# A change to a kernel

A Trainium2 kernel in Tile. Each change is traced through the code before it is run; then its result is given, and at the end why.

## The inputs

The reference program's inputs, by name, type and shape:

~~~text
x: float32 [384, 1024]
src: int32 [6528]
dst: int32 [6528]
edge_type_5: int32 [6528]
L0_gnn_edge_type_weights: float32 [4]
L0_gnn_wq: float32 [1024, 1024]
L0_gnn_bq: float32 [1024]
L0_gnn_wk: float32 [1024, 1024]
L0_gnn_bk: float32 [1024]
L0_gnn_wv: float32 [1024, 1024]
L0_gnn_bv: float32 [1024]
L0_gnn_wiq: float32 [1024, 1024]
L0_gnn_biq: float32 [1024]
L0_gnn_wik: float32 [1024, 1024]
L0_gnn_bik: float32 [1024]
L0_gnn_wiv: float32 [1024, 1024]
L0_gnn_biv: float32 [1024]
L0_gnn_wo: float32 [1024, 1024]
L0_gnn_bo: float32 [1024]
~~~

## The kernel

This version passes the check below. Parts that the changes do not touch are left out, as marked.

~~~python
from contextlib import ExitStack
import concourse.bass as bass
import concourse.tile as tile
from concourse import mybir
from concourse.masks import make_identity
from concourse._compat import with_exitstack
F32 = mybir.dt.float32
F32R = mybir.dt.float32r
# ... lines 9 to 14 stand in the diff
AX = mybir.AxisListType
N, D, NT, KT, NP = 384, 1024, 3, 8, 8
E = 6528
EC = E // 128
# ... lines 19 to 21 left out
def gnn_kernel(ctx: ExitStack, tc: tile.TileContext, x, edges, erows, etw, wq, wk, wv, wiq, wik, wiv, wo,
               bcol, bo, out):
    nc = tc.nc
    const = ctx.enter_context(tc.tile_pool(name="const", bufs=1))
    big = ctx.enter_context(tc.tile_pool(name="big", bufs=1))
    wpool = ctx.enter_context(tc.tile_pool(name="wpool", bufs=4))
    work = ctx.enter_context(tc.tile_pool(name="work", bufs=2))
# ... lines 29 to 41 stand in the diff
    chunks += [("iv", k) for k in range(8)] + [("k", m) for m in range(8)]
    for p in range(8):
        chunks += [("iq", p), ("ik", p)]
    chunks += [("o", k) for k in range(8)]
    W = {"v": wv, "q": wq, "k": wk, "iq": wiq, "ik": wik, "iv": wiv, "o": wo}
    raw, whl = {}, {}
    NCH = len(chunks)
    def load(w):
        if w >= NCH:
            return
# ... lines 52 to 69 stand in the diff
                nc.vector.tensor_scalar(hi, raw[w], sc, None, op0=OP.mult)
            else:
                nc.scalar.activation(hi, raw[w], AF.Copy, scale=sc)
        elif dve:
            nc.vector.tensor_copy(hi, raw[w])
        else:
            nc.scalar.activation(hi, raw[w], AF.Copy)
    def split_lo(w, eng=None):
        if w < NCH:
# ... lines 79 to 108 stand in the diff
    xt = [xall[:, t * D:(t + 1) * D] for t in range(NT)]
    xn = [xall[:, (NT + t) * D:(NT + t + 1) * D] for t in range(NT)]
    ert = work.tile([128, N], F32, tag="e", name="er", bufs=EB)
    er = ert[:, :2 * EC].bitcast(I32)
    for t in range(NT):
        nc.sync.dma_start(xt[t], x[t * 128:(t + 1) * 128, :])
    nc.sync.dma_start(er, erows)
    load(0)
    ed = const.tile([128, 3 * EC], I32, name="ed")
    nc.sync.dma_start(ed, edges)
    load(1)
    bc = const.tile([128, 48], F32, name="bc")
    nc.sync.dma_start(bc, bcol)
    ew = const.tile([128, 4], F32, name="ew")
    nc.sync.dma_start(ew, etw.partition_broadcast(128))
    ident = const.tile([128, 128], F32, name="ident")
    make_identity(nc, ident)
    upper = const.tile([128, 128], F32, name="upper")
    small = const.tile([128, 48], F32, name="small")
    epsc, sq, dump = (small[:, c:c + 1] for c in range(3))
    w8, vmax = small[:, 4:16], small[:, 16:24]
# ... lines 130 to 137 stand in the diff
    key, cnt, val = (edge[:, c, :] for c in range(3))
    idx = edge[:, 3, :].bitcast(I32)
    tmpe = ed.bitcast(F32).rearrange("p (a c) -> p a c", a=3)
    tabs = [dram.tile([CELLS + 128, 1], F32, name=f"tab{g}") for g in range(NTAB)]
    ma = const.tile([128, NT, N], F32, name="ma")
    krow = dram.tile([EC, 128], F32, name="krow")
    zero = work.tile([128, N], F32, tag="e", name="zero", bufs=EB)
    mbt = {}
    def mask_consts():
        nc.gpsimd.memset(upper, 1.0)
        nc.gpsimd.memset(ones, 1.0)
        nc.gpsimd.affine_select(upper, upper, pattern=[[1, 128]], compare_op=OP.is_gt, fill=0.0, base=0,
                                channel_multiplier=-1)
        nc.gpsimd.iota(dump.bitcast(I32), pattern=[[0, 1]], base=CELLS, channel_multiplier=1)
# ... lines 152 to 182 left out
    kf = ert[:, :2 * EC]
# ... lines 184 to 189 left out
    PA = 6
# ... lines 191 to 194 left out
    def key_load(g, s):
        if s == 0:
            t = work.tile([128, 2, NT, N], F32, tag="pt", name="rows")
            krv[g] = t.rearrange("p a k n -> p (a k n)")
        c0, c1 = parts(g)[s]
        dst = krv[g][:, s * PA * 128:(s * PA + c1 - c0) * 128]
# ... lines 201 to 213 left out
    def mask_index(j0, j1):
        k, n, i, t0 = (a.rearrange("p (r j) -> p r j", r=NTAB)[:, :, j0:j1] for a in (key, cnt, idx, tmpe[:, 0, :]))
        nc.vector.scalar_tensor_tensor(t0, n, 2.0 * CELLS, k, op0=OP.mult, op1=OP.add)
        nc.vector.tensor_scalar(i, t0, w8[:, 8:9], None, op0=OP.min)
    def mask_scatter(i):
        c = sc_order[i]
        nc.gpsimd.indirect_dma_start(out=tabs[c // RNG],
                                     out_offset=bass.IndirectOffsetOnAxis(ap=idx[:, c:c + 1], axis=0),
                                     in_=val[:, c:c + 1], in_offset=None)
    def mask_load(g):
        assert nsc[0] == EC
        if g % 2 == 0:
            mbt["t"] = work.tile([128, 2, NT, N], F32, tag="pt", name="mbs")
        mbt[g] = mbt["t"][:, g % 2, :, :]
        nc.gpsimd.dma_start(mbt[g], tabs[g][:CELLS, :].rearrange("(j p m) o -> p j (m o)", p=128, m=N))
    def mask_select(g):
        nc.vector.copy_predicated(ma, mbt[g].bitcast(I32), mbt[g])
    hT = gtile("g1")
# ... lines 232 to 238 stand in the diff
        nc.vector.bn_aggr(lnt[:, 2 * t:2 * t + 2],
                          lnt[:, 30 + 12 * t:42 + 12 * t].rearrange("p (a b) -> p a b", a=2))
        if t < 2:
            nc.scalar.mul(negm[:, t:t + 1], lnt[:, 2 * t:2 * t + 1], -1.0)
    def ln_root():
        nc.scalar.activation(root, var, AF.Sqrt, bias=epsc, scale=0.25)
        nc.scalar.activation(vq, var, AF.Identity, bias=epsc, scale=0.25)
    def ln_rstd():
        nc.vector.reciprocal(inv, root)
        nc.vector.tensor_tensor(inv, inv, vq, OP.mult)
# ... lines 249 to 255 stand in the diff
    def ln_sub(t, c0, c1, eng):
        src, dst = xt[t][:, c0:c1], xn[t][:, c0:c1]
        if eng is nc.scalar:
            nc.scalar.activation(dst, src, AF.Identity, bias=negm[:, t:t + 1])
        elif eng is nc.gpsimd:
            nc.gpsimd.tensor_tensor(dst, src, lnt[:, 2 * t:2 * t + 1].to_broadcast([128, c1 - c0]), OP.subtract)
        else:
            nc.vector.tensor_scalar(dst, src, lnt[:, 2 * t:2 * t + 1], None, op0=OP.subtract)
# ... lines 264 to 270 stand in the diff
            pss.append(ps)
        return pss
    def ln_hi(t, half, ps, eng=None):
        hi = hT[:, 0, half * 4:half * 4 + 4, t * 128:(t + 1) * 128]
        if eng is None:
            nc.scalar.activation(hi, ps.rearrange("p (k n) -> p k n", k=4), AF.Relu)
        else:
            eng.tensor_scalar(hi, ps.rearrange("p (k n) -> p k n", k=4), 0.0, None, op0=OP.max)
    def ln_lo(t, half, ps):
        hi = hT[:, 0, half * 4:half * 4 + 4, t * 128:(t + 1) * 128]
        lo = hT[:, 1, half * 4:half * 4 + 4, t * 128:(t + 1) * 128]
        nc.vector.scalar_tensor_tensor(lo, ps.rearrange("p (k n) -> p k n", k=4), 0.0, hi.bitcast(F32),
# ... lines 283 to 304 left out
    load(2)
    load(3)
    for s in range(NTAB):
# ... lines 308 to 311 left out
    ln_sub(2, 0, 512, nc.vector)
    ln_sub(2, 512, D, nc.vector)
    p1 = ln_transpose(1)
    warm(WARM[2])
# ... lines 316 to 327 stand in the diff
    ln_root()
    ln_lo(0, 0, p0[0])
    ln_lo(1, 0, p1[0])
# ... lines 331 to 337 left out
    split(1, nc.gpsimd)
    split_hi(2)
    softplus_b()
    mask_keys()
    def mm3(ps, lhi, llo, rhi, rlo, first, last):
        nc.tensor.matmul(ps, lhi, rhi, start=first, stop=False)
        nc.tensor.matmul(ps, lhi, rlo, start=False, stop=False)
        nc.tensor.matmul(ps, llo, rhi, start=False, stop=last)
    def colmm(ps, w, src, k):
        hi, lo = whl[w]
        mm3(ps[:, :N], hi[:, k * 128:(k + 1) * 128], lo[:, k * 128:(k + 1) * 128],
            src[:, 0, k, :], src[:, 1, k, :], k == 0, k == KT - 1)
# ... lines 350 to 367 stand in the diff
            post.append(lambda: nc.vector.scalar_tensor_tensor(vT[:, 1, k, :], vF[:, k, :], u_v, vT[:, 0, k, :],
                                                               op0=OP.mult, op1=OP.subtract))
    w = 0
    pend, post = [], []
    def flush(last=False):
        while pend:
            pend.pop(0)()
        while last and post:
            post.pop(0)()
    def slot_head(w):
        if w > 0:
            split_hi(w + 2)
# ... lines 380 to 398 stand in the diff
            slot_head(w)
            ps = bank("g")
            if w == 0:
                al = (0, N)
                for a, b, ks, (n0, n1) in ((0, 0, range(KT), (0, 256)), (0, 0, range(KT), (256, N)),
                                           (1, 0, range(4), al), (0, 1, range(4), al), (1, 0, range(4, KT), al),
                                           (0, 1, range(4, KT), al)):
                    for k in ks:
                        nc.tensor.matmul(ps[:, n0:n1], whl[0][a][:, k * 128:(k + 1) * 128], src[:, b, k, n0:n1],
                                         start=(a == b == k == n0 == 0), stop=(b == 1 and k == KT - 1))
            else:
                for k in range(KT):
                    colmm(ps, w, src, k)
                    if w == 1 and k == 3:
                        ln_row()
                        flush()
                    if k == 6:
# ... lines 416 to 426 stand in the diff
    def extra_v(m):
        detect(m)
    def detect(s):
# ... lines 430 to 432 left out
        if s < NTAB:
            table_clear(s)
        if 3 <= s < 6:
            key_load(1, s - 3)
        if 9 <= s < 12:
            key_load(2, s - 9)
# ... lines 439 to 458 stand in the diff
            mask_detect(sc_order[i])
            if i + 1 == NTAB * JI[1]:
                mask_index(JI.pop(0), JI[0])
# ... lines 462 to 467 left out
    def scatters(n):
        for _ in range(n):
# ... lines 470 to 472 left out
    g2 = gtile("g2").rearrange("p a k n -> p (a k n)")
    vF = g2.bitcast(F32)[:, 0:KT * N].rearrange("p (k n) -> p k n", k=KT)
    vT = g2.bitcast(F16)[:, 2 * KT * N:].rearrange("p (a k n) -> p a k n", a=2, k=KT)
# ... lines 476 to 483 stand in the diff
        for t in range(NT):
            for h in range(2):
                mm3(accs[t * 2 + h], vT[:, 0, k, t * 128:(t + 1) * 128], vT[:, 1, k, t * 128:(t + 1) * 128],
                    hi[:, h * 512:(h + 1) * 512], lo[:, h * 512:(h + 1) * 512], k == 0, k == KT - 1)
        bounds(w)
        detects(2)
# ... lines 490 to 499 stand in the diff
        nc.vector.tensor_reduce(vmax[:, i:i + 1], accs[i], axis=AX.X, op=OP.max, apply_absolute_value=True)
    def v2_top():
        nc.vector.tensor_tensor(u_sum, u_v, u_iv, OP.mult)
        nc.vector.tensor_tensor(t_sum, t_v, t_iv, OP.mult)
        nc.vector.tensor_scalar(bias_ao, bc[:, 40:48], u_sum, None, op0=OP.mult)
        nc.vector.tensor_reduce(vmax[:, 6:7], bias_ao, axis=AX.X, op=OP.max, apply_absolute_value=True)
        nc.vector.tensor_reduce(t_v2, vmax[:, 0:7], axis=AX.X, op=OP.max)
    def v2_scale():
        ps = bank("g")
        nc.tensor.transpose(ps[:, :128], t_v2.to_broadcast([128, 128]), ident)
# ... lines 510 to 519 stand in the diff
    def extra_k(m):
# ... lines 521 to 815 stand in the diff
    import numpy as np
    import concourse.bacc as bacc
    from concourse.bass_utils import run_bass_kernel_spmd
    def rows(w):
        return np.ascontiguousarray(np.asarray(w).reshape(8, 128, 8, 128).transpose(0, 3, 2, 1)).reshape(8, 128, 1024)
    def cols(w):
        return np.ascontiguousarray(np.asarray(w).T).reshape(8, 128, 1024)
    ins = {
        "x": np.asarray(x),
        "edges": np.ascontiguousarray(np.concatenate(
            [np.asarray(a).reshape(EC, 128).T for a in (src, dst, edge_type_5)], axis=1)),
# ... lines 827 to 831 left out
        "bcol": np.ascontiguousarray(np.concatenate(
            [np.asarray(b).reshape(8, 128).T for b in (L0_gnn_bq, L0_gnn_bk, L0_gnn_bv, L0_gnn_biq, L0_gnn_bik, L0_gnn_biv)],
            axis=1)),
# ... lines 835 to 838 left out
    for name, a in ins.items():
        arrays[f"in_{name}_dram"] = a
        args.append(nc.dram_tensor(f"in_{name}_dram", a.shape, mybir.dt.from_np(a.dtype), kind="ExternalInput").ap())
    args.append(nc.dram_tensor("out_0_dram", (N, D), F32, kind="ExternalOutput").ap())
# ... lines 843 to 846 left out
~~~

## The check

Each version is built for the chip and then run in the instruction-level simulator with its race detector on. The run must end, and the outputs must be finite and agree with the reference within bounds. A version can fail by a data race, a semaphore race, a deadlock, NaN or inf, wrong values, a read of memory that it has not written, or a refusal by the build. The simulator fills memory that was never written with NaN and refuses most reads of bytes that still belong to an earlier tile. Tile gives a tile its slot at its first write; tiles of one tag take their slots in the order in which the code first writes them, while other ready work may be reordered; a deadlock over slots is found when the kernel is built.

## Change 1, to the kernel above

~~~diff
--- before.py
+++ after.py
@@ -9,6 +9,7 @@
 I32 = mybir.dt.int32
 F16 = mybir.dt.float16
 PSC = 32768.0
+LN_PSC = 10.397207708399179
 BF16 = mybir.dt.bfloat16
 AF = mybir.ActivationFunctionType
 OP = mybir.AluOpType
@@ -29,13 +30,20 @@
     psum = ctx.enter_context(tc.tile_pool(name="psum", bufs=2, space=bass.MemoryType.PSUM))
     dram = ctx.enter_context(tc.tile_pool(name="dram", bufs=1, space=bass.MemoryType.DRAM))
     ctx.enter_context(tc.manual_schedule())
+    ACT, DVE, POOL, SP = nc.scalar, nc.vector, nc.gpsimd, nc.sync
     EB = 6
     NTAB, RNG = 3, EC // 3
     JI = [0, 1, 3, 5, 8, 11, 14, RNG]
     WARM = (20, 6, 0)
+    PRE, RATE, RATE2, AVLAG = 11.3, 2.72, 2.72, 6
+    ON_POOL = {(j, 1) for j in range(24)}
+    SUMS = {w: 1 for w in range(5, 16)}
+    SUMS.update({w: 1 + w % 2 for w in range(16, 24)})
+    SUMS.update({w: 1 for w in range(24, 32)})
+    SUMS[24] = 2
     DETECTS = (0, 3, 6, 2, 2, 2, 4, 4, 4, 2, 2, 2, 2, 2, 2, 2)
     def bank(tag):
-        return psum.tile([128, 512], F32, tag=tag, name=tag, bufs={"g": 3, "a": 1}.get(tag, 2))
+        return psum.tile([128, 512], F32, tag=tag, name=tag, bufs={"g": 3, "a": 1, "s": 4}[tag])
     def gtile(tag):
         return big.tile([128, 2, KT, N], F32R, tag=tag, name=tag)
     chunks = [("v", m) for m in range(8)] + [("q", m) for m in range(8)]
@@ -52,18 +60,24 @@
         n, m = chunks[w]
         raw[w] = wpool.tile([128, D], F32, tag="raw", name="raw", bufs=4)
         nc.sync.dma_start(raw[w], W[n][m])
+    def scaled(w):
+        return w > 33 or w == 32
     def weight_scale(w):
-        return {"iv": u_iv, "o": u_o}.get(chunks[w][0])
-    def split_hi(w, dst=None, dve=False):
+        n = chunks[w][0]
+        if n in ("iq", "ik"):
+            return u_g[n[1]] if scaled(w) else None
+        return {"iv": u_iv, "o": u_o}.get(n)
+    def planes_of(w):
+        if chunks[w][0] not in ("iv", "o"):
+            whl[w] = [wpool.tile([128, D], F32R, tag="whl", name="whl", bufs=8) for _ in range(2)]
+        else:
+            t = wpool.tile([128, 2, D], F16, tag="whl", name="whl", bufs=8)
+            whl[w] = [t[:, 0, :], t[:, 1, :]]
+    def split_hi(w, dve=False):
         if w >= NCH:
             return
-        if dst is None:
-            t = wpool.tile([128, 2, D], F32R, tag="whl", name="whl", bufs=4)
-            dst = t.rearrange("p a n -> p (a n)")
+        planes_of(w)
         sc = weight_scale(w)
-        if sc is not None:
-            dst = dst.bitcast(F16)
-        whl[w] = dst[:, 0:D], dst[:, D:2 * D]
         hi = whl[w][0]
         if sc is not None:
             if dve:
@@ -79,30 +93,33 @@
             hi, lo = whl[w]
             sc = weight_scale(w)
             if sc is not None:
+                hi = hi.bitcast(F32) if chunks[w][0] in ("iq", "ik") else hi
                 nc.vector.scalar_tensor_tensor(lo, raw[w], sc, hi, op0=OP.mult, op1=OP.subtract)
             else:
                 (eng or nc.vector).tensor_tensor(lo, raw[w], hi.bitcast(F32), OP.subtract)
-    scan = big.tile([128, 3, D], F32, tag="g4", name="scan")
-    def scan_load(i):
-        if 0 <= i < 16:
-            nc.sync.dma_start(scan[:, i % 3, :], (wiv if i < 8 else wo)[i % 8])
-    def scan_sum(i):
-        if 0 <= i < 16:
-            x = scan[:, i % 3, :]
-            nc.scalar.activation(x, x, AF.Abs, accum_out=l1[:, 1 + i // 8, i % 8:i % 8 + 1])
-            if i % 8 == 7:
-                nc.scalar.activation(l1b[:, 1 + i // 8, :], l1[:, 1 + i // 8, :], AF.Copy)
+    scans = [("iv", m, 1) for m in range(8)] + [("iq", m, 2) for m in range(8)] + [("ik", m, 3) for m in range(8)]
+    scans += [("o", m, 4) for m in range(8)]
+    scan, nscan = [big.tile([128, 3, D], F32, tag="g5", name="scan")], [0, 0]
+    def scan_load(n):
+        for i in range(nscan[0], min(nscan[0] + n, nscan[1] + 3, 32)):
+            SP.dma_start(scan[0][:, i % 3, :], W[scans[i][0]][scans[i][1]])
+            nscan[0] = i + 1
+    def scan_sum(n):
+        for i in range(nscan[1], min(nscan[1] + n, nscan[0])):
+            x, (_, m, j) = scan[0][:, i % 3, :], scans[i]
+            ACT.activation(x, x, AF.Abs, accum_out=l1[:, j, m:m + 1])
+            nscan[1] = i + 1
     def power(t, u, src):
         nc.vector.tensor_reduce(t, src, axis=AX.X, op=OP.max)
         nc.vector.tensor_scalar(t.bitcast(I32), t.bitcast(I32), 0x7F800000, None, op0=OP.bitwise_and)
         nc.vector.tensor_scalar(t, t, 1.0e-30, 2.0 ** -14, op0=OP.max, op1=OP.mult)
         nc.vector.reciprocal(u, t)
-    def bound(i, t, u):
-        ps = bank("g")
-        nc.tensor.matmul(ps[:, 0:8], ones.to_broadcast([128, 128]), l1b[:, i, :], start=True, stop=True)
+    def bound(i, t, u, tag="g"):
+        ps = bank(tag)
+        nc.tensor.matmul(ps[:, 0:8], ones.to_broadcast([128, 128]), l1h[:, i, 0:8], start=True, stop=True)
         power(t, u, ps[:, 0:8])
-    def split(w, lo_eng=None, dst=None, hi_dve=False):
-        split_hi(w, dst, hi_dve)
+    def split(w, lo_eng=None):
+        split_hi(w)
         split_lo(w, lo_eng)
     G3 = gtile("g3")
     xall = G3.bitcast(F32).rearrange("p a k n -> p (a k n)")
@@ -130,8 +147,8 @@
     t_v, u_v, t_iv, u_iv, t_v2, u_v2, t_o, u_o, t_sum, u_sum, t_out = (small[:, c:c + 1] for c in range(24, 35))
     ones = small[:, 36:37].bitcast(BF16)[:, 0:1]
     bias_ao = small[:, 40:48]
-    l1 = const.tile([128, 3, 8], F32, name="l1")
-    l1b = const.tile([128, 3, 8], BF16, name="l1b")
+    l1 = const.tile([128, 5, 9], F32, name="l1")
+    l1h = l1.bitcast(BF16).rearrange("p a (c two) -> p a c two", two=2)[:, :, :, 1]
     nc.vector.memset(epsc, EPS / 4)
     nc.scalar.activation(sq, epsc, AF.Sqrt)
     edge = const.tile([128, 4, EC], F32, name="edge")
@@ -232,7 +249,7 @@
     lnt = work.tile([128, N], F32, tag="e", name="lnt", bufs=EB)
     var, negm, root, vq, inv, rstd = (lnt[:, c:c + NT] for c in (4, 8, 12, 16, 20, 24))
     var = lnt[:, 1:2 * NT:2]
-    rrow = work.tile([128, 2, N], F32R, tag="qs", name="rrow").bitcast(F32)[:, 0, :]
+    rrow = work.tile([128, N], F32, tag="rb", name="rrow", bufs=2)
     def ln_bn(t, h):
         nc.vector.bn_stats(lnt[:, 30 + 12 * t + 6 * h:36 + 12 * t + 6 * h], xt[t][:, h * 512:(h + 1) * 512])
     def ln_mean(t):
@@ -249,7 +266,7 @@
         nc.vector.tensor_tensor(root, root, inv, OP.add)
         nc.vector.reciprocal(rstd, root)
     def ln_row():
-        ps = bank("t")
+        ps = bank("s")
         for t in range(NT):
             nc.tensor.transpose(ps[:, t * 128:(t + 1) * 128], rstd[:, t:t + 1].to_broadcast([128, 128]), ident)
         nc.scalar.activation(rrow, ps[:, :N], AF.Copy)
@@ -264,7 +281,7 @@
     def ln_transpose(t):
         pss = []
         for half in range(2):
-            ps = bank("st"[half] if t < 2 else "ga"[half])
+            ps = bank("s" if t < 2 else "ga"[half])
             for j in range(4):
                 k = half * 4 + j
                 nc.tensor.transpose(ps[:, j * 128:(j + 1) * 128], xn[t][:, k * 128:(k + 1) * 128], ident)
@@ -316,12 +333,11 @@
     ln_hi(1, 0, p1[0])
     ln_hi(1, 1, p1[1])
     p2 = ln_transpose(2)
-    t0 = wpool.tile([128, 2, D], F32R, tag="whl", name="whl", bufs=4)
-    whl[0] = (t0[:, 0, :], t0[:, 1, :])
+    planes_of(0)
     for c in (slice(0, 512), slice(512, D)):
-        nc.scalar.activation(t0[:, 0, c], raw[0][:, c], AF.Copy)
+        ACT.activation(whl[0][0][:, c], raw[0][:, c], AF.Copy)
     for c in (slice(0, 512), slice(512, D)):
-        nc.gpsimd.tensor_tensor(t0[:, 1, c], raw[0][:, c], t0[:, 0, c].bitcast(F32), OP.subtract)
+        POOL.tensor_tensor(whl[0][1][:, c], raw[0][:, c], whl[0][0][:, c].bitcast(F32), OP.subtract)
     load(4)
     ln_hi(2, 0, p2[0], nc.vector)
     ln_hi(2, 1, p2[1])
@@ -350,18 +366,18 @@
     def evac(ps, hi, lo, bias):
         nc.scalar.activation(hi, ps[:, :N], AF.Identity, bias=bias)
         nc.vector.scalar_tensor_tensor(lo, ps[:, :N], bias, hi.bitcast(F32), op0=OP.add, op1=OP.subtract)
-    def evac_row(ps, hi, lo, bias):
+    def evac_row(ps, hi, lo, bias, then=None):
         f = work.tile([128, N], F32, tag="e", name="f", bufs=EB)
         nc.vector.tensor_tensor(f, ps[:, :N], rrow, OP.mult)
         nc.scalar.activation(hi, f, AF.Identity, bias=bias)
         post.append(lambda: nc.vector.scalar_tensor_tensor(lo, f, bias, hi.bitcast(F32), op0=OP.add, op1=OP.subtract))
+        if then:
+            post.extend(then)
     def evac_v(ps, m, bias):
         f = work.tile([128, N], F32, tag="e", name="f", bufs=EB)
         nc.vector.tensor_tensor(f, ps[:, :N], rrow, OP.mult)
         nc.scalar.activation(vF[:, m, :], f, AF.Identity, bias=bias)
         nc.scalar.activation(f, vF[:, m, :], AF.Abs, accum_out=l1[:, 0, m:m + 1])
-        if m == 7:
-            nc.scalar.activation(l1b[:, 0, :], l1[:, 0, :], AF.Copy)
     def v_planes(k):
         if 0 <= k < KT:
             nc.scalar.activation(vT[:, 0, k, :], vF[:, k, :], AF.Copy, scale=u_v)
@@ -380,19 +396,18 @@
         v_planes(w - 9)
         if w != 1:
             flush()
-        scan_sum(w - 5)
+        scan_sum(SUMS.get(w, 0))
         split_lo(w + 2)
         while post:
             post.pop(0)()
         load(w + 5)
-        scan_load(w - 3)
+        if w >= 3:
+            scan_load(3)
     def bounds(w):
         if w == 8:
             bound(0, t_v, u_v)
         if w == 13:
             bound(1, t_iv, u_iv)
-        if w == 21:
-            bound(2, t_o, u_o)
     def proj(src, dst, bidx, extra=None):
         nonlocal w
         for m in range(8):
@@ -416,11 +431,17 @@
                         bounds(w)
                     if w == 26 and k == 3:
                         v2_scale()
+                    if w == 25 and k == 3:
+                        x_turn("q")
+                    if w == 26 and k == 6:
+                        g_scale("q")
             if dst is None:
                 pend.append(lambda ps=ps, m=m: evac_v(ps, m, bc[:, bidx * 8 + m:bidx * 8 + m + 1]))
             else:
                 pend.append(lambda ps=ps, m=m: evac_row(ps, dst[:, 0, m, :], dst[:, 1, m, :],
-                                                        bc[:, bidx * 8 + m:bidx * 8 + m + 1]))
+                                                        bc[:, bidx * 8 + m:bidx * 8 + m + 1],
+                                                        [lambda: x_max("k", m, dst)] + [lambda: x_top("k")] * (m == 7)
+                                                        if bidx == 1 else None))
             if extra:
                 extra(m)
             w += 1
@@ -439,20 +460,6 @@
         detects(DETECTS[s])
         if s >= 3:
             scatters(2)
-        residual(s - 8)
-    res = big.tile([128, NT, D], F32, tag="g5", name="res")
-    xb = [res[:, t, :] for t in range(NT)]
-    bob = {}
-    def residual(k):
-        if k == 0:
-            t = work.tile([128, 2, 2, N], F32R, tag="ks", name="bot")
-            bob["b"] = t.bitcast(F32).rearrange("p a k n -> p (a k n)")[:, 0:D]
-            nc.sync.dma_start(bob["b"], bo.partition_broadcast(128))
-        if 1 <= k < 4:
-            nc.sync.dma_start(xb[k - 1], x[(k - 1) * 128:k * 128, :])
-    def residual_add(i):
-        y = res[:, i // 2, i % 2 * 512:i % 2 * 512 + 512]
-        nc.gpsimd.tensor_tensor(y, y, bob["b"][:, i % 2 * 512:i % 2 * 512 + 512], OP.add)
     nde = [0]
     def detects(n):
         for i in range(nde[0], min(EC, nde[0] + n)):
@@ -476,8 +483,47 @@
     proj(hT, None, 2, extra_v)
     qT = gtile("g3")
     proj(hT, qT, 0, extra_q)
-    vhl = big.tile([128, NT, 2 * NP, 2, 64], F16, tag="g4", name="vhl")
-    accs = [bank("ststag"[i]) for i in range(6)]
+    cols = const.tile([128, 64], F32, name="cols")
+    ncol = [0]
+    def col(n=1):
+        c = ncol[0]
+        ncol[0] += n
+        return cols[:, c:c + n]
+    GI = {"q": 2, "k": 3}
+    amax, top, t_g, u_g = ({n: col(w) for n in "qk"} for w in (8, 1, 1, 1))
+    ba = {n: col(8) for n in "qk"}
+    cc, nscale, smx, jk8 = col(), col(), col(), col(8)
+    SMALL = 2.0 ** -10
+    def x_max(n, k, src):
+        DVE.tensor_reduce(amax[n][:, k:k + 1], src[:, 0, k, :].bitcast(F32), axis=AX.X, op=OP.max,
+                          apply_absolute_value=True)
+    def x_top(n):
+        DVE.tensor_reduce(top[n], amax[n], axis=AX.X, op=OP.max)
+    def x_turn(n):
+        ps = bank("s")
+        nc.tensor.transpose(ps[:, :128], top[n].to_broadcast([128, 128]), ident)
+        DVE.tensor_reduce(top[n], ps[:, :128], axis=AX.X, op=OP.max)
+    def bias_sums():
+        for n in "qk":
+            b = bc[:, 24:32] if n == "q" else bc[:, 32:40]
+            ACT.activation(jk8, b, AF.Abs, accum_out=l1[:, GI[n], 8:9])
+    def g_scale(n):
+        ps = bank("s")
+        nc.tensor.matmul(ps[:, 0:9], ones.to_broadcast([128, 128]), l1h[:, GI[n], :], start=True, stop=True)
+        DVE.tensor_reduce(smx, ps[:, 0:8], axis=AX.X, op=OP.max)
+        DVE.scalar_tensor_tensor(smx, smx, top[n], ps[:, 8:9], op0=OP.mult, op1=OP.add)
+        DVE.tensor_scalar(t_g[n].bitcast(I32), smx.bitcast(I32), 0x7F800000, None, op0=OP.bitwise_and)
+        DVE.tensor_scalar(t_g[n], t_g[n], SMALL, 2.0 ** -14, op0=OP.max, op1=OP.mult)
+        DVE.reciprocal(u_g[n], t_g[n])
+        DVE.tensor_scalar(ba[n], bc[:, 24:32] if n == "q" else bc[:, 32:40], u_g[n], None, op0=OP.mult)
+    def common_scale():
+        DVE.tensor_tensor(cc, u_g["q"], u_g["k"], OP.mult)
+        DVE.reciprocal(nscale, cc)
+        DVE.tensor_scalar(nscale, nscale, -0.125, None, op0=OP.mult)
+    def mask_scale(j):
+        DVE.tensor_scalar(ma[:, j, :], ma[:, j, :], cc, -3.0e38, op0=OP.mult, op1=OP.max)
+    vhl = {}
+    accs = [bank("ssssag"[i]) for i in range(6)]
     for k in range(8):
         slot_head(w)
         hi, lo = whl[w]
@@ -490,10 +536,10 @@
         scatters(2)
         if k == 0:
             mask_base()
+        x_max("q", k, qT)
         w += 1
     def v2_early():
-        t = work.tile([128, 2, N], F32R, tag="nat", name="tv", bufs=2)
-        tv = t.bitcast(F32).rearrange("p a n -> p (a n)")[:, :512]
+        tv = work.tile([128, 512], F32, tag="tv", name="tv", bufs=1)
         nc.scalar.activation(tv, accs[5], AF.Copy)
         accs[5] = tv
     def v2_max(i):
@@ -510,10 +556,9 @@
         power(t_v2, u_v2, ps[:, :128])
         nc.vector.tensor_scalar(bias_ao, bias_ao, u_v2, 0.5, op0=OP.mult, op1=OP.mult)
         nc.vector.scalar_tensor_tensor(t_out, t_v2, 2.0, t_sum, op0=OP.mult, op1=OP.mult)
-        nc.vector.tensor_tensor(t_out, t_out, t_o, OP.mult)
     def v2_evac(i):
         t, h = divmod(i, 2)
-        hi, lo = (vhl[:, t, h * 8:h * 8 + 8, s, :] for s in range(2))
+        hi, lo = (vhl["t"][:, t, h * 8:h * 8 + 8, s, :] for s in range(2))
         a = accs[i].rearrange("p (a b) -> p a b", a=8)
         nc.scalar.activation(hi, a, AF.Copy, scale=u_v2)
         post.append(lambda: nc.vector.scalar_tensor_tensor(lo, a, u_v2, hi, op0=OP.mult, op1=OP.subtract))
@@ -521,295 +566,263 @@
         if m == 0:
             pend.extend((lambda i=i: v2_max(i)) for i in (3, 4))
             pend.append(v2_top)
+        if m == 2:
+            vhl["t"] = big.tile([128, NT, 2 * NP, 2, 64], F16, tag="g4", name="vhl")
         if 2 <= m < 5:
             pend.extend((lambda i=i: v2_evac(i)) for i in ((5, 0), (1, 2), (3, 4))[m - 2])
         scatters(2)
         if m >= 5:
             mask_load(m - 5)
-        if m >= 2:
-            residual_add(m - 2)
     v2_early()
     for i in (5, 0, 1, 2):
         v2_max(i)
     kT = gtile("g2")
+    x_top("q")
+    bias_sums()
     proj(hT, kT, 1, extra_k)
     flush(True)
-    ao = gtile("g1").bitcast(F16).rearrange("p a k n -> p (a k n)")[:, :2 * KT * N]
-    ao = ao.rearrange("p (a k n) -> p a k n", a=2, k=KT)
-    issues = []
-    stacks = {}
-    gps = {}
-    def qk_done(w):
-        n, p = chunks[w]
-        q2 = nc.scalar if p == 0 else nc.sync
-        nat = work.tile([128, 2, N], F32R, tag="nat", name="nat", bufs=2)
-        evac(gps[w], nat[:, 0, :], nat[:, 1, :], bc[:, (3 if n == "iq" else 4) * 8 + p:(3 if n == "iq" else 4) * 8 + p + 1])
-        nf = nat.bitcast(F32)
-        if n == "iq":
-            qs = work.tile([128, 2, N], F32R, tag="qs", name="qs")
-            qf = qs.bitcast(F32)
-            copies = [(nc.sync, qf[0:64, 0, :], nf[0:64, 0, :]), (q2, qf[64:128, 0, :], nf[0:64, 1, :]),
-                      (nc.sync, qf[0:64, 1, :], nf[64:128, 1, :]), (q2, qf[64:128, 1, :], nf[64:128, 0, :])]
-            stacks["q", p] = qs
-        else:
-            ks = work.tile([128, 2, 2, N], F32R, tag="ks", name="ks")
-            kf = ks.bitcast(F32)
-            copies = [(q2 if r else nc.sync, kf[r * 64:(r + 1) * 64, o, :, :], nf[o * 64:(o + 1) * 64, :, :])
-                      for o in range(2) for r in range(2)]
-            stacks["k", p] = ks
-        for q, a, b in copies:
-            issue = lambda q=q, a=a, b=b: q.dma_start(a, b)
-            if q is nc.scalar:
-                issues.append(issue)
-            else:
-                issue()
-    tasks, later = [], []
-    def run_later():
-        todo = later[:]
-        later.clear()
-        for f in todo:
-            f()
-    def run_tasks():
-        while tasks:
-            tasks.pop(0)()
-    def qk_head(w):
-        if pendq:
-            pendq.pop(0)()
-        if 0 < w - W0 < NTAB:
-            mask_select(w - W0)
-        split_hi(w + 2)
-        while issues:
-            issues.pop(0)()
-        eng = nc.gpsimd if (w + 2) % 2 == PAR else None
-        if w + 2 >= WO:
-            later.append(lambda: later.append(lambda: split_lo(w + 2)))
-        elif eng is None and now[0] >= 0:
-            later.append(lambda: split_lo(w + 2))
-        else:
-            split_lo(w + 2, eng)
-        load(w + 5)
-        if w == W0:
-            mask_select(0)
-    def fill_qk():
-        nonlocal w
-        for p in range(8):
-            for n in ("iq", "ik"):
-                tasks.append(lambda w=w: qk_head(w))
-                if now[0] < 0:
-                    run_tasks()
-                gps[w] = bank("g")
-                src = qT if n == "iq" else kT
-                for k in range(KT):
-                    colmm(gps[w], w, src, k)
-                    yield 3
-                pendq.append(lambda w=w: qk_done(w))
-                w += 1
-        tasks.append(lambda: pendq.pop(0)())
-    pendq = []
-    W0 = 32
-    WO = NCH - 8
-    DT = (0,)
-    PRE, RATE, RATE_O, RATE_E = 84, 7.9, 8, 8
-    WSTEPS = (35, 37, 41, 44, 47, 51)
-    PAR, ODVE = 1, ()
-    otile = {}
-    oacc = {}
-    KH = 4
-    def wo_prep(k):
-        dst = None
-        if k == 4:
-            otile[0] = gtile("g3").rearrange("p a k n -> p (a k n)")
-        if 4 <= k < 7:
-            g, b = otile[0], (k - 4) * 2048
-            dst = g[:, b:b + 2048]
-        split_hi(WO + k, dst, k in ODVE)
-        later.append(lambda: later.append(lambda: split_lo(WO + k)))
-        load(WO + k + 3)
-    def omm(t, h, k, c=(0, 512)):
-        hi, lo = (a[:, h * 512 + c[0]:h * 512 + c[1]] for a in whl[WO + k])
-        mm3(oacc[t, h][:, c[0]:c[1]], ao[:, 0, k, t * 128:(t + 1) * 128], ao[:, 1, k, t * 128:(t + 1) * 128],
-            hi, lo, k in (0, KH), k in (KH - 1, KT - 1))
-    OT = [(0, 0), (0, 1), (1, 0), (1, 1), (2, 0), (2, 1)]
-    OREADY = 18
-    now = [-1]
-    wready = [0, 0] + [99] * 6
-    def ysum(a, c=(0, 512)):
-        t, h = OT[a]
-        y = xb[t][:, h * 512 + c[0]:h * 512 + c[1]]
-        nc.vector.scalar_tensor_tensor(y, oacc[t, h][:, c[0]:c[1]], t_out, y, op0=OP.mult, op1=OP.add)
-        return y
-    ysums = []
-    def flush_y(n=6):
-        for _ in range(min(n, len(ysums))):
-            ysum(ysums.pop(0))
-    def fill_o():
-        first = [(a, k) for c in (0, 2) for a in range(3) for k in (c, c + 1)]
-        first += [(a, k) for a in range(3, 6) for k in range(KH)]
-        for a, k in first:
-            while now[0] < wready[k] or now[0] < 6 * k + OREADY:
-                yield 0
-            if k == 0:
-                oacc[OT[a]] = bank("g")
-            omm(*OT[a], k)
-            if k == KH - 1:
-                ysums.append(a)
-            yield 4
-        bank_step = (0, 0, 0, 49, 50)
-        todo = [(a, k) for k in range(KH, 7) for a in (0, 1, 3, 4, 2)]
-        while todo:
-            ready = [q for q in todo if now[0] >= max(6 * q[1] + OREADY, wready[q[1]], bank_step[q[0]])]
-            if not ready:
-                yield 0
-                continue
-            a, k = ready[0]
-            todo.remove(ready[0])
-            if k == KH:
-                oacc[OT[a]] = bank("gggss"[a])
-            omm(*OT[a], k)
-            yield 4
-    st_ps, es, sts, tps, avs, aof = {}, {}, {}, {}, {}, {}
-    S = 48
-    def do_S(i):
-        h, t = divmod(i, 3)
-        p, o = divmod(h, 2)
-        qs, ks = stacks["q", p], stacks["k", p]
-        ps = st_ps[i] = bank("s")
-        for s in range(2):
-            nc.tensor.matmul(ps[:, :N], qs[:, o, t * 128:(t + 1) * 128], ks[:, o, s, :], start=(s == 0), stop=(s == 1))
-    def do_ttr(i):
-        t = i % 3
-        e = es[i] = work.tile([128, N], F32, tag="e", name="e", bufs=EB)
-        s = sts[i] = work.tile([128, 4], F32, tag="s", name="s", bufs=10)
-        nc.vector.tensor_tensor_reduce(e, st_ps.pop(i)[:, :N], ma[:, t, :], -0.125, 3.0e38, OP.add, OP.min, s[:, 0:1])
-    def do_exp(i):
-        s = sts[i]
-        nc.scalar.activation(es[i], es[i], AF.Exp, bias=s[:, 0:1], scale=-1.0, accum_out=s[:, 1:2])
-    ptv, plv = [], []
+    g1 = gtile("g1").rearrange("p a k n -> p (a k n)")
+    aoT = g1.bitcast(F16)[:, :2 * KT * N].rearrange("p (a k n) -> p a k n", a=2, k=KT)
+    res = g1.bitcast(F32)[:, KT * N:].rearrange("p (a n) -> p a n", a=NT)
+    xb = [res[:, t, :] for t in range(NT)]
+    bob = scan[0][:, 2, :]
+    W0, WO, J = w, NCH - 8, 24
+    qk2, gps, oacc, ptv = {}, {}, {}, []
+    sps, es, sts, pls, avs, sums, rb = {}, {}, {}, {}, {}, {}, {}
+    rrd = dram.tile([8, 2 * N], F32, name="rrd")
+    TERMS = ((0, 0), (1, 0), (0, 1))
+    OT = [(0, 0, 512), (0, 512, D), (1, 0, 512), (1, 512, D), (2, 0, 512), (2, 512, 768), (2, 768, D)]
+    tasks = {}
+    def task(name, eng, dur, fn, deps=(), lag=0.2):
+        tasks[name] = (eng, dur, fn, [d for d in deps if d in tasks], lag)
     def pt_setup():
         for _ in range(2):
-            f = work.tile([128, 2, NT, N], F32, tag="pt", name="pt").rearrange("p a k n -> p (a k n)").bitcast(F16)
+            f = work.tile([128, 2 * NT * N], F32, tag="pt", name="pt").bitcast(F16)
             ptv.extend(f[:, j * 6 * N:(j + 1) * 6 * N].rearrange("p (c n) -> p c n", c=6) for j in range(2))
-        f = ptv.pop()
-        plv.extend(f[:, 2 * j:2 * j + 2, :] for j in range(3))
-    def do_norm(i):
-        s = sts[i]
-        nc.vector.reciprocal(s[:, 2:3], s[:, 1:2])
-        if i % 3 in DT:
-            nc.vector.tensor_scalar(s[:, 2:3], s[:, 2:3], PSC, None, op0=OP.mult)
+    def chunk_mm(c, k):
+        if k == 0:
+            gps[c] = bank("g")
+        colmm(gps[c], c, qT if chunks[c][0] == "iq" else kT, k)
+    def qk_hi(c):
+        n, p = chunks[c]
+        g = n[1]
+        t = qk2[g, p] = work.tile([128, 2, N], F16, tag=g + "2", name=g + "2", bufs=3)
+        if scaled(c):
+            ACT.activation(t[:, 0, :], gps[c][:, :N], AF.Identity, bias=ba[g][:, p:p + 1])
         else:
-            nc.gpsimd.tensor_tensor(es[i], es[i], s[:, 2:3].to_broadcast([128, N]), OP.mult)
-    planes = {}
-    def do_high(i):
-        planes[i] = plv[i // 3 % 3]
-        nc.scalar.activation(planes[i][:, 0, :], es[i], AF.Copy, scale=sts[i][:, 2:3])
-    def do_low(i):
-        pl = planes[i]
-        nc.vector.scalar_tensor_tensor(pl[:, 1, :], es.pop(i), sts[i][:, 2:3], pl[:, 0, :], op0=OP.mult, op1=OP.subtract)
-    def do_turn(i):
-        h, t = divmod(i, 3)
-        nc.sync.dma_start_transpose(ptv[h % 3][:, :, t * 128:(t + 1) * 128],
-                                    planes.pop(i).rearrange("p a n -> p (a n)"))
-    def turn_mm(i):
-        ps = tps[i] = bank("t")
-        for k in range(3):
-            nc.tensor.transpose(ps[:, k * 128:(k + 1) * 128], es[i][:, k * 128:(k + 1) * 128], ident)
-    def do_pt(i):
-        h, t = divmod(i, 3)
-        pt = ptv[h % 3]
-        hi, lo = (pt[:, s * 3:s * 3 + 3, t * 128:(t + 1) * 128] for s in range(2))
-        pv = tps.pop(i)[:, :N].rearrange("p (k n) -> p k n", k=3)
-        nc.scalar.activation(hi, pv, AF.Copy, scale=PSC)
-        later.append(lambda: nc.vector.scalar_tensor_tensor(lo, pv, PSC, hi, op0=OP.mult, op1=OP.subtract))
-    TERMS = ((0, 0), (1, 0), (0, 1))
-    def av_mm(p):
+            f = fq[c] = work.tile([128, N], F32, tag="f", name="f", bufs=2)
+            ACT.activation(f, gps[c][:, :N], AF.Identity, bias=ba[g][:, p:p + 1], scale=u_g[g])
+            ACT.activation(t[:, 0, :], f, AF.Copy)
+    fq = {}
+    def qk_lo(c):
+        n, p = chunks[c]
+        t = qk2[n[1], p]
+        ps = gps.pop(c)
+        if scaled(c):
+            DVE.scalar_tensor_tensor(t[:, 1, :], ps[:, :N], ba[n[1]][:, p:p + 1], t[:, 0, :],
+                                     op0=OP.add, op1=OP.subtract)
+        else:
+            DVE.tensor_tensor(t[:, 1, :], fq[c], t[:, 0, :], OP.subtract)
+    def do_S(j):
+        p, t = divmod(j, 3)
+        q, k = qk2["q", p], qk2["k", p]
+        sps[j] = [bank("s"), bank("s")]
+        for i, (a, b) in enumerate(((0, 0), (0, 1), (1, 0))):
+            for o in range(2):
+                r = slice(o * 64, o * 64 + 64)
+                nc.tensor.matmul(sps[j][o][:, :N], q[r, a, t * 128:(t + 1) * 128], k[r, b, :],
+                                 start=(i == 0), stop=(i == 2))
+    def do_ttr(j, o):
+        if o == 0:
+            sts[j] = work.tile([128, 2], F32, tag="st", name="st", bufs=5)
+            es[j] = {}
+            if j % 3 == 0:
+                sums[j // 3] = work.tile([128, 12], F32, tag="sm", name="sm", bufs=3)
+        es[j][o] = work.tile([128, N], F32, tag="e", name="e", bufs=EB)
+        DVE.tensor_tensor_reduce(es[j][o], sps[j][o][:, :N], ma[:, j % 3, :], nscale, 3.0e38, OP.add, OP.min,
+                                 sts[j][:, o:o + 1])
+        if o == 1:
+            DVE.tensor_scalar(sts[j], sts[j], LN_PSC, None, op0=OP.add)
+    def do_exp(j, o):
+        p, t = divmod(j, 3)
+        c = 3 * o + t
+        ACT.activation(es[j][o], es[j][o], AF.Exp, bias=sts[j][:, o:o + 1], scale=-1.0, accum_out=sums[p][:, c:c + 1])
+    def do_hi(j, o):
+        pls[j, o] = work.tile([128, 2, N], F16, tag="pp", name="pp", bufs=PB)
+        ACT.activation(pls[j, o][:, 0, :], es[j][o], AF.Copy)
+    def do_lo(j, o, eng):
+        eng.tensor_tensor(pls[j, o][:, 1, :], es[j][o], pls[j, o][:, 0, :], OP.subtract)
+    def do_turn(j, o):
+        p, t = divmod(j, 3)
+        SP.dma_start_transpose(ptv[(2 * p + o) % 4][:, :, t * 128:(t + 1) * 128],
+                               pls.pop((j, o)).rearrange("p a n -> p (a n)"))
+    def do_row(p):
+        SP.dma_start(rrd[p].rearrange("(c p) -> p c", p=128), sums[p][:, 6:12])
+        t = rb[p] = work.tile([128, N], F32, tag="rb", name="rb", bufs=2)
+        for o in range(2):
+            SP.dma_start(t[o * 64:o * 64 + 64, :], rrd[p, o * N:(o + 1) * N].partition_broadcast(64))
+    def do_av(p):
         ps = avs[p] = bank("a")
         for k in range(3):
             for j, (sv, sp) in enumerate(TERMS):
                 for o in range(2):
                     h = 2 * p + o
-                    nc.tensor.matmul(ps[o * 64:o * 64 + 64, :N], vhl[:, k, h, sv, :], ptv[h % 3][:, 3 * sp + k, :],
+                    nc.tensor.matmul(ps[o * 64:o * 64 + 64, :N], vhl["t"][:, k, h, sv, :], ptv[h % 4][:, 3 * sp + k, :],
                                      start=(k == 0 and j == 0), stop=(k == 2 and j == 2))
-    def do_ao(p):
-        f = aof[p] = work.tile([128, N], F32, tag="aof", name="aof")
-        nc.scalar.activation(f, avs.pop(p)[:, :N], AF.Identity, scale=0.5 / PSC, bias=bias_ao[:, p:p + 1])
-    def do_aos(p):
-        nc.scalar.activation(ao[:, 0, p, :], aof[p], AF.Copy)
-        nc.gpsimd.tensor_tensor(ao[:, 1, p, :], aof[p], ao[:, 0, p, :], OP.subtract)
-    gens = [fill_qk(), fill_o()]
-    credit = [0.0]
-    def fill(n):
-        credit[0] += n
-        while credit[0] > 0 and gens:
-            try:
-                c = next(gens[0])
-            except StopIteration:
-                gens.pop(0)
+    def ao_f(p):
+        DVE.scalar_tensor_tensor(rb[p], avs.pop(p)[:, :N], 0.5, rb[p], op0=OP.mult, op1=OP.mult)
+    def ao_hi(p):
+        ACT.activation(aoT[:, 0, p, :], rb[p], AF.Identity, bias=bias_ao[:, p:p + 1])
+    def ao_lo(p):
+        DVE.scalar_tensor_tensor(aoT[:, 1, p, :], rb.pop(p), bias_ao[:, p:p + 1], aoT[:, 0, p, :],
+                                 op0=OP.add, op1=OP.subtract)
+    def omm(a, k):
+        t, c0, c1 = OT[a]
+        if k == 0:
+            oacc[a] = bank("g" if a < 3 else "s")
+        hh, ll = (z[:, c0:c1] for z in whl[WO + k])
+        mm3(oacc[a][:, :c1 - c0], aoT[:, 0, k, t * 128:(t + 1) * 128], aoT[:, 1, k, t * 128:(t + 1) * 128],
+            hh, ll, k == 0, k == KT - 1)
+    def finish(a):
+        t, c0, c1 = OT[a]
+        y = xb[t][:, c0:c1]
+        DVE.scalar_tensor_tensor(y, oacc[a][:, :c1 - c0], t_out, y, op0=OP.mult, op1=OP.add)
+        SP.dma_start(out[t * 128:(t + 1) * 128, c0:c1], y)
+    def residual(i):
+        t, h = divmod(i, 2)
+        c = slice(h * 512, h * 512 + 512)
+        POOL.tensor_tensor(xb[t][:, c], xb[t][:, c], bob[:, c], OP.add)
+    def out_bound():
+        bound(4, t_o, u_o, "a")
+        DVE.tensor_tensor(t_out, t_out, t_o, OP.mult)
+    def k_scale():
+        g_scale("k")
+        common_scale()
+    PB = 6
+    freed, tiles = {}, []
+    for c in range(W0 - 4, NCH):
+        tiles += [c] * (1 if c >= WO else 2)
+    for c in range(W0, NCH):
+        i = tiles.index(c) + (c < WO) - 8
+        freed[c] = tiles[i] if i >= 0 else -1
+    def planes_tasks(c):
+        if c >= W0 + 5:
+            task(("load", c), "SP", 0.1, lambda: load(c), [("lo", c - 4), ("load", c - 1)], 3.5)
+        if c >= W0 + 2:
+            task(("hi", c), "ACT", 0.95 if c < WO else 1.04, lambda: split_hi(c),
+                 [("load", c), ("hi", c - 1), ("mm", freed[c], KT - 1)])
+            task(("lo", c), "DVE", 1.2, lambda: split_lo(c), [("hi", c)])
+    task("sel0", "DVE", 1.27, lambda: mask_select(0))
+    task("x_k", "PE", 0.3, lambda: x_turn("k"), (), 0.6)
+    task("g_k", "PE", 0.1, k_scale, ["x_k"], 2.4)
+    task("g_kd", "DVE", 2.0, lambda: None, ["x_k"])
+    task("sel1", "DVE", 1.27, lambda: mask_select(1), ["sel0"])
+    task("sel2", "DVE", 1.27, lambda: mask_select(2), ["sel1"])
+    for t in range(NT):
+        task(("ms", t), "DVE", 0.33, lambda t=t: mask_scale(t), ["sel2", "g_k"])
+    task("pt", "SP", 0.0, pt_setup, ["sel2"])
+    for t in range(NT):
+        task(("xb", t), "SP", 0.1, lambda t=t: SP.dma_start(xb[t], x[t * 128:(t + 1) * 128, :]), (), 3)
+    task("bob", "SP", 0.1, lambda: SP.dma_start(bob, bo.partition_broadcast(128)), (), 3)
+    for p in range(8):
+        for n in ("iq", "ik"):
+            c = W0 + 2 * p + (n == "ik")
+            planes_tasks(c)
+            for k in range(KT):
+                task(("mm", c, k), "PE", 0.51, lambda c=c, k=k: chunk_mm(c, k), [("lo", c), ("qlo", c - 3)] if k == 0 else [])
+            task(("qhi", c), "ACT", 0.56 if scaled(c) else 0.97, lambda c=c: qk_hi(c),
+                 [("mm", c, 7), "g_k" if n == "ik" else "", ("S", 3 * p - 7)])
+            task(("qlo", c), "DVE", 0.53, lambda c=c: qk_lo(c), [("qhi", c)])
+        for j in range(3 * p, 3 * p + 3):
+            t = j % 3
+            task(("S", j), "PE", 0.56, lambda j=j: do_S(j),
+                 [("qlo", W0 + 2 * p), ("qlo", W0 + 2 * p + 1), ("ttr", j - 2, 0), ("ttr", j - 2, 1)])
+            for o in range(2):
+                task(("ttr", j, o), "DVE", 0.54 + 0.1 * o, lambda j=j, o=o: do_ttr(j, o),
+                     [("S", j), ("lo", j - 3, o), ("ms", j), ("ttr", j, 0) if o else "", ("row", p - 3)])
+            for o in range(2):
+                task(("exp", j, o), "ACT", 0.6, lambda j=j, o=o: do_exp(j, o), [("ttr", j, 1)])
+                task(("ehi", j, o), "ACT", 0.41, lambda j=j, o=o: do_hi(j, o),
+                     [("exp", j, o)] + [("turn", j - 3, a) for a in range(2)])
+                e = POOL if (j, o) in ON_POOL else DVE
+                task(("lo", j, o), "POOL" if e is POOL else "DVE", 1.0 if e is POOL else 0.55,
+                     lambda j=j, o=o, e=e: do_lo(j, o, e), [("ehi", j, o)])
+                task(("turn", j, o), "SP", 0.7, lambda j=j, o=o: do_turn(j, o), [("lo", j, o), ("av", p - 2), "pt"], 2.0)
+        task(("rec", p), "DVE", 0.11, lambda p=p: DVE.reciprocal(sums[p][:, 6:12], sums[p][:, 0:6]),
+             [("exp", j, o) for j in range(3 * p, 3 * p + 3) for o in range(2)])
+        task(("row", p), "SP", 0.3, lambda p=p: do_row(p), [("rec", p), ("aolo", p - 2)], 6.0)
+        if p == 0:
+            task("ob", "PE", 0.1, out_bound)
+        task(("av", p), "PE", 1.66, lambda p=p: do_av(p),
+             [("turn", j, o) for j in range(3 * p, 3 * p + 3) for o in range(2)] + [("aof", p - 1), "ob"])
+        task(("aof", p), "DVE", 0.5, lambda p=p: ao_f(p), [("av", p), ("row", p)])
+        task(("aohi", p), "ACT", 0.5, lambda p=p: ao_hi(p), [("aof", p)])
+        task(("aolo", p), "DVE", 0.53, lambda p=p: ao_lo(p), [("aohi", p)])
+    for i in range(6):
+        task(("res", i), "POOL", 1.2, lambda i=i: residual(i), [("xb", i // 2), "bob", ("lo", 20, 1)])
+    for k in range(8):
+        planes_tasks(WO + k)
+        for a in range(7):
+            task(("o", a, k), "PE", 0.64 if a < 5 else 0.32, lambda a=a, k=k: omm(a, k),
+                 [("lo", WO + k), ("aolo", k)] + ([("qlo", WO - 3 + a)] if a < 3 else [("ttr", J - 1 - (a < 5), a % 2)] if k == 0 else []))
+            if k == 7:
+                task(("fin", a), "DVE", 0.6, lambda a=a: finish(a), [("o", a, 7), ("res", 2 * OT[a][0] + (a > 4) + (a in (1, 3)))], 2.0)
+    stream = [("mm", c, k) for c in range(W0, WO) for k in range(KT)]
+    stream += [("o", a, k) for k in range(6) for a in range(3)]
+    stream += [("o", a, k) for k in range(6) for a in range(3, 7)] + [("o", a, 6) for a in range(7)]
+    first = int(PRE / 0.51)
+    pe, cr = stream[:first], 0.0
+    pe.insert(9, "x_k")
+    pe.insert(13, "g_k")
+    stream = stream[first:]
+    for j in range(J + AVLAG + 1):
+        if j < J:
+            pe.append(("S", j))
+        for half in range(2):
+            cr += RATE / 2 if j < J else RATE2 / 2
+            while cr > 0 and stream:
+                cr -= tasks[stream[0]][1]
+                pe.append(stream.pop(0))
+            if half == 0 and j == 5:
+                pe.append("ob")
+            if half == 0 and j >= AVLAG and (j - AVLAG) % 3 == 0 and (j - AVLAG) // 3 < 8:
+                pe.append(("av", (j - AVLAG) // 3))
+    pe += stream + [("o", a, 7) for a in range(7)]
+    at, now = {}, 0.0
+    for n in pe:
+        at[n] = now
+        now += tasks[n][1]
+    users = {n: [] for n in tasks}
+    for n, t in tasks.items():
+        for d in t[3]:
+            users[d].append(n)
+    due = {}
+    def needed(n):
+        if n not in due:
+            eng, dur, _, _, lag = tasks[n]
+            d = min([needed(u) for u in users[n]], default=now) - dur - lag
+            due[n] = min(d, at.get(n, d))
+        return due[n]
+    import sys
+    sys.setrecursionlimit(10000)
+    end, free, left = {}, dict.fromkeys(("PE", "ACT", "DVE", "POOL", "SP"), 0.0), dict(tasks)
+    while left:
+        best = None
+        for n, (eng, dur, _, deps, lag) in left.items():
+            if eng == "PE" and n != pe[0]:
                 continue
-            if c == 0:
-                credit[0] = 0.0
-                return
-            credit[0] -= c
-    fill(PRE)
-    pt_setup()
-    wp = 2
-    t_at, a_at = {}, {}
-    for h in range(16):
-        for t in (1, 2):
-            t_at.setdefault(3 * h + 7 if h < 15 else 3 * h + 5 + t, []).append(3 * h + t)
-        if h % 2:
-            a_at[3 * h + 10 if h < 15 else 3 * h + 9] = h // 2
-    for i in range(S + 12):
-        now[0] = i
-        r = RATE if len(gens) == 2 else RATE_O if i < S else RATE_E
-        fill(r / 2)
-        if i < S:
-            do_S(i)
-        fill(r / 2)
-        if 0 <= i - 1 < S:
-            do_ttr(i - 1)
-        run_later()
-        if 0 <= i - 4 < S and (i - 4) % 3 in DT:
-            do_low(i - 4)
-        if 0 <= i - 2 < S:
-            do_exp(i - 2)
-        if 0 <= i - 3 < S:
-            do_norm(i - 3)
-            if (i - 3) % 3 in DT:
-                do_high(i - 3)
-        for x in t_at.get(i, []):
-            turn_mm(x)
-        if i in a_at:
-            av_mm(a_at[i])
-        for x in t_at.get(i - 1, []):
-            do_pt(x)
-        if i - 1 in a_at:
-            do_ao(a_at[i - 1])
-        if i - 2 in a_at:
-            do_aos(a_at[i - 2])
-        run_tasks()
-        if 0 <= i - 4 < S and (i - 4) % 3 in DT:
-            do_turn(i - 4)
-        if i in WSTEPS:
-            wo_prep(wp)
-            wready[wp] = i + 3
-            wp += 1
-        flush_y()
-    while gens:
-        now[0] = 999
-        fill(999)
-    flush_y()
-    def finish(a, c=(0, 512)):
-        t, h = OT[a]
-        y = ysum(a, c)
-        nc.sync.dma_start(out[t * 128:(t + 1) * 128, h * 512 + c[0]:h * 512 + c[1]], y)
-    for a in range(5):
-        omm(*OT[a], 7)
-        finish(a)
-    for c in ((0, 256), (256, 512)):
-        oacc[OT[5]] = bank("t")
-        for k in range(KH, 8):
-            omm(*OT[5], k, c)
-        finish(5, c)
+            if all(d in end for d in deps):
+                start = max([free[eng]] + [end[d] for d in deps])
+                key = (start, needed(n))
+                if best is None or key < best[0]:
+                    best = key, n
+        (start, _), n = best
+        eng, dur, fn, _, lag = left.pop(n)
+        free[eng] = start + dur
+        end[n] = start + dur + lag
+        if eng == "PE":
+            pe.pop(0)
+        fn()
 def kernel(x, src, dst, edge_type_5, L0_gnn_edge_type_weights, L0_gnn_wq, L0_gnn_bq, L0_gnn_wk, L0_gnn_bk,
            L0_gnn_wv, L0_gnn_bv, L0_gnn_wiq, L0_gnn_biq, L0_gnn_wik, L0_gnn_bik, L0_gnn_wiv, L0_gnn_biv,
            L0_gnn_wo, L0_gnn_bo):
~~~

### Trace

1. The diff, hunk by hunk.
   - Constants: `LN_PSC`, engine aliases, `ON_POOL`, `SUMS`, and PSUM tags g:3, a:1, s:4.
   - Weight planes: `scaled`, `planes_of` (tag `whl`, bufs 8), `split_hi` and `split_lo`, with iq/ik chunks scaled by `u_g`.
   - Scans: `scan` moves to `g5`, with 32 scans into `l1` [128,5,9]. `l1h` is the bf16 high half.
   - LayerNorm: `rrow` goes to tag `rb`; `ln_row` and `ln_transpose` use bank "s".
   - Evacuation: `evac_row` gains `then`; `slot_head` uses `SUMS`; `proj` calls `x_turn("q")` and `g_scale("q")`.
   - Old `residual` is removed. `cols` [128,64] in const holds `amax`, `top`, `t_g`, `u_g`, `ba`, `cc`, `nscale`.
   - `vhl` is made at m == 2 on `g4`; `tv` gets its own tag.
   - The tail becomes a task table, list-scheduled at build time and emitted under `manual_schedule`.

2. PSUM. 3 + 1 + 4 = 8 banks of 2 KiB, the whole 16 KiB. The printed calls use "g", "a" and "s" only. `accs` is `"ssssag"`: four s, one a, one g. `v2_early` copies accs[5] out, which releases the g bank. Calls inside the omitted lines cannot be checked. This closes on the printed lines.

3. Scans. At w = 3, `scan_load(3)` gives min(3, 0+3, 32): loads 0..2. At w = 5 one sum is taken, then load 3 goes to slot 0, whose reader (sum 0) stands earlier in the program. Sums by w = 12 are 8, so `bound(1)` at w = 13 has all of iv. Through w = 15 there are 11; w = 16..23 adds 1,2,1,2,1,2,1,2 = 12, giving 23; w = 24 adds 2, giving 25; w = 25..31 adds 7, giving 32. iq scans are numbers 8..15, done before `g_scale("q")` at w = 26. ik scans (16..23) are done at w = 24, and o scans at w = 31. `bias_sums` writes column 8 of rows 2 and 3 before `proj(hT, kT, 1, extra_k)`. `g_scale` therefore reads nine written columns.

4. `g1` reuse. The tile has 2*8*384*4 = 24576 bytes. `aoT` takes 6144 fp16 = 12288 bytes, and `res` takes the fp32 part from KT*N = 3072 on, 3072 values. The parts abut without overlap, and the tile follows hT's last projection. `scan[0][:, 2, :]` as `bob` is loaded after scan 29, the last in slot 2, has been summed.

5. Closures in `proj`. The inner `lambda: x_max("k", m, dst)` is built inside a lambda whose parameter is `m=m`, so it keeps its own m. For m = 7 `x_top("k")` is appended, and `flush(True)` runs it before the tasks. `top["k"]` is written before `x_turn("k")`.

6. Scale for each inner chunk. `chunks` gives 8 v, 8 q, 8 iv, 8 k, then pairs: 32 = iq0, 33 = ik0, 34 = iq1, 35 = ik1. NCH = 56 and WO = 48. `return u_g[n[1]] if scaled(w) else None` with `w > 33 or w == 32`: chunk 32 takes `u_g["q"]`, 33 takes none, 34 takes `u_g["q"]`, 35 takes `u_g["k"]`. `u_g["q"]` is written in `g_scale("q")` at w = 26, before `split_hi(32)` in `slot_head(30)`. `split_hi(33)` in `slot_head(31)` needs no scale. Question: is `u_g["k"]` written before `split_hi(35)`? Its only writer is `DVE.reciprocal(u_g[n], t_g[n])` in `g_scale("k")`, called from `k_scale`, task "g_k".

7. Dependencies of ("hi", 35). `[("load", c), ("hi", c - 1), ("mm", freed[c], KT - 1)]`, filtered by `if d in tasks`. Load tasks exist only for c >= 37, so ("load", 35) drops. `tiles` begins 28,28,29,29,...; index(35) = 14, i = 14 + 1 - 8 = 7, tiles[7] = 31, and ("mm", 31, 7) is no task. ("hi", 34) remains. For 34, i = 5 gives chunk 30, also no task, and ("hi", 33) does not exist, so ("hi", 34) has no dependency. "g_k" is in neither list; only `qhi` of an ik chunk and `ms` name it.

8. The scheduler by hand. Every engine begins free at 0.0. ("hi", 34) on ACT starts at 0 and frees ACT at 0.95, with end 0.95 + 0.2 = 1.15. ("hi", 35) can start at 1.15. No other ACT task is ready then: the first `qhi` needs eight matmuls of 0.51. On PE, `first = int(11.3 / 0.51)` = 22, "x_k" is inserted at 9 and "g_k" at 13. ("mm", 32, 0) has no surviving dependency, so PE starts at 0. Nine matmuls end at 4.59, x_k occupies PE to 4.89, three more matmuls reach 6.42, and g_k starts at 6.42. Its x_k dependency ended at 5.49.

9. Emission order. The loop picks the smallest `(start, needed(n))` and calls `fn()` at once. Start 1.15 precedes 6.42, so `split_hi(35)` is emitted before `k_scale`; `needed` only breaks ties of start. ("lo", 35) at about 2.3 on DVE, or a little later behind the selects, can also come ahead, and it reads the same scale. A read that stands ahead of its writer in the traced program gets no wait on that writer; Tile would instead make the later reciprocal wait for the read.

10. Contents of that column. `col` assigns `amax` q and k to 0..15, `top` to 16 and 17, `t_g` to 18 and 19, `u_g` to 20 and 21. `u_g["k"]` is column 21. `cols` is a const tile with bufs=1 and no memset. Writes before that point are to `amax`, `top`, `t_g["q"]`, `u_g["q"]`, `ba["q"]`, `smx` and `jk8`; none covers column 21. `nc.scalar.activation(hi, raw[w], AF.Copy, scale=sc)` thus takes a per-partition scale from unwritten bytes. Chunk 35 feeds every score of heads 2 and 3, so the value is used.

11. Remaining places, briefly. S matmuls for o = 0 and 1 use row groups 0..63 and 64..127 and write separate banks, as the Trainium skill's PSUM page asks of different row tiles. `do_av` writes partitions 0..63 and 64..127 of one bank, two column halves in different quadrants, from full-height operands. POOL tasks touch SBUF only. `ms` tasks name g_k, so `cc` and `nscale` are ready for `ttr`.

12. Weighing. The unwritten scale read by chunk 35's split is fixed by build-time order and met on every run, before the rewritten attention produces anything. With NaN fill it would also spread as NaN, but the first event is the read of column 21 before its only write. The forecast is a failure by a read of never-written memory, with NaN on the way as the nearest alternative name.

Verdict before the run: it reads memory that it has not written, or goes out of bounds (chance of passing: 4 in 100).

### Result

The version deadlocked.

~~~text
DeadlockException: Deadlock detected!
Tile s_1479 (needed by I-1480, InstMatmult from kernel.py::504) is waiting for a slot of tag 's' (without tag= or offset=, a tile's tag is its name) of pool 'psum' (bufs=4); all of that tag's slots are held by s_1084, s_1085, s_1086, s_1087.
If the tiles on a line above must be live at the same time, raise bufs= for their tag or give some of them another tag.
  line 856, in kernel: with tile.TileContext(nc) as tc:
~~~

## Trying a fix

Line 504, counted from the diff's hunk header, is the transpose in `x_turn`. It wants s_1479. The four holders s_1084 to s_1087 match the four "s" entries of `accs`, made by `bank("ssssag"[i])`. The call `x_turn("q")` comes at w == 25, but `v2_evac` frees those banks only from w == 27, and needs `u_v2`, whose `v2_scale` matmul stands at w == 26, behind the blocked transpose on TensorE. The new `bank("s")` in `x_turn` sets this off; `g_scale("q")` at w == 26 repeats it. Both q calls need a tag with room: "g" lost its accumulator in `v2_early`. The k calls come after the evacuation and can stay. Separately, trace steps 6 to 10 hold: ("hi", 35) reads `u_g["k"]` before "g_k", so ik splits need that dependency.

~~~diff
--- before.py
+++ after.py
@@ -433,7 +433,7 @@
                         v2_scale()
                     if w == 25 and k == 3:
-                        x_turn("q")
+                        x_turn("q", "g")
                     if w == 26 and k == 6:
-                        g_scale("q")
+                        g_scale("q", "g")
             if dst is None:
                 pend.append(lambda ps=ps, m=m: evac_v(ps, m, bc[:, bidx * 8 + m:bidx * 8 + m + 1]))
@@ -500,6 +500,6 @@
     def x_top(n):
         DVE.tensor_reduce(top[n], amax[n], axis=AX.X, op=OP.max)
-    def x_turn(n):
-        ps = bank("s")
+    def x_turn(n, tag="s"):
+        ps = bank(tag)
         nc.tensor.transpose(ps[:, :128], top[n].to_broadcast([128, 128]), ident)
         DVE.tensor_reduce(top[n], ps[:, :128], axis=AX.X, op=OP.max)
@@ -508,6 +508,6 @@
             b = bc[:, 24:32] if n == "q" else bc[:, 32:40]
             ACT.activation(jk8, b, AF.Abs, accum_out=l1[:, GI[n], 8:9])
-    def g_scale(n):
-        ps = bank("s")
+    def g_scale(n, tag="s"):
+        ps = bank(tag)
         nc.tensor.matmul(ps[:, 0:9], ones.to_broadcast([128, 128]), l1h[:, GI[n], :], start=True, stop=True)
         DVE.tensor_reduce(smx, ps[:, 0:8], axis=AX.X, op=OP.max)
@@ -711,5 +711,5 @@
         if c >= W0 + 2:
             task(("hi", c), "ACT", 0.95 if c < WO else 1.04, lambda: split_hi(c),
-                 [("load", c), ("hi", c - 1), ("mm", freed[c], KT - 1)])
+                 [("load", c), ("hi", c - 1), ("mm", freed[c], KT - 1), "g_k" if chunks[c][0] == "ik" else ""])
             task(("lo", c), "DVE", 1.2, lambda: split_lo(c), [("hi", c)])
     task("sel0", "DVE", 1.27, lambda: mask_select(0))
~~~

At w == 25 the "g" tag holds the current projection bank and the transpose; at w == 26 it holds the projection bank, the `v2_scale` bank and the `g_scale` bank, three at most, since `slot_head` evacuates the previous one first. "g_k" stands at place 13 of `pe` and needs no chunk 35 plane, so no cycle arises. Chunk 35's split moves behind the scale. What remains is risk from the rewritten tail's slots and numeric bounds, never yet reached. Chance of passing: 66 in 100.

The patched version passed the check.

The run confirms that the patched version builds and meets the check's bounds (it was not run on a chip). Moving the two "q" requests to "g" cures the fault for the check and leaves the "k" calls on "s". The "g_k" dependency was not tested alone; it gives up the early split of chunk 35. For the later ik chunks it is more order than needed, since their matmul dependencies already follow `k_scale`.

## Why change 1 failed

By the check's text, a tile takes its slot at its first write. Tile releases a held slot only after the last use of the tile in it. Under `manual_schedule` TensorE takes its instructions in the order written, so a blocked request also holds back whatever later matmul the release depends on. Before the change no `x_turn` or `g_scale` stood between the accumulators and their evacuation, and `v2_scale`, which does stand there, used "g".

On a chip. The build stops while the instructions are being ordered, so no program exists and nothing reaches a chip.

The trace in hindsight. Step 2 went wrong. It added "3 + 1 + 4 = 8 banks", noted "four s, one a, one g" for `accs`, and closed, without following how long the four "s" tiles live. Step 3 placed `g_scale("q")` at w = 26, and step 5 followed the "k" maxima, but no step asked which slot `x_turn("q")` would get. Setting `if w == 25 and k == 3` beside `if 2 <= m < 5:` shows the request ahead of the first release.

On the second fault, steps 6 to 10 hold: ("hi", 35) can be emitted at 1.15 and reads `u_g["k"]`, whose writer `k_scale` starts at 6.42. The build stopped before any run could show it. Step 12 erred in ranking this fault first: a deadlock found at build time precedes any read.

To carry over. When a change merges PSUM tags or adds a `bank()` call between accumulators and their evacuation, list for each request of that tag the tiles still awaiting a read in program order; a bank total that fits does not settle it.
